# A change to a kernel

A Trainium2 kernel in Tile for eight cores. Each change is traced through the code before it is run; then its result is given, and at the end why.

## The inputs

From the reference program:

~~~python
kernel_name = 'mk_adj_resnorm_d2_adj_r2_7df60a'
~~~

The reference program's inputs, by name, type and shape, before any split over the cores:

~~~text
x: bfloat16 [16, 512, 256]
adj: bfloat16 [16, 512, 512]
L0_gnn_W1: bfloat16 [512, 256]
L0_gnn_b1: bfloat16 [512]
L0_gnn_gamma: bfloat16 [512]
L0_gnn_beta: bfloat16 [512]
L0_gnn_W2: bfloat16 [256, 512]
L0_gnn_b2: bfloat16 [256]
L1_gnn_Wv: bfloat16 [256, 256]
L1_gnn_bv: bfloat16 [256]
L1_gnn_aw: bfloat16 [512, 1]
L1_gnn_ab: bfloat16 [1]
L1_gnn_Wk: bfloat16 [3, 256, 256]
L1_gnn_bk: bfloat16 [3, 256]
~~~

## The kernel

This version passes the check below. Parts that the changes do not touch are left out, as marked.

~~~python
import random
import concourse.bass as bass
import concourse.tile as tile
from concourse import mybir
from concourse.libnrt import PhysicalAddress, get_dma_mask_from_physical, logical_to_physical_core_id
from concourse.masks import make_identity
BF = mybir.dt.bfloat16
F32 = mybir.dt.float32
ALU = mybir.AluOpType
ACTF = mybir.ActivationFunctionType
P = 128
C = 512
D = 256
DH = 512
EPS = 1e-5
NBANK = 7
LAT = {
    ("PE", "ACT"): 197, ("PE", "DVE"): 196, ("PE", "POOL"): 220, ("PE", "PE"): 0,
    ("ACT", "DVE"): 142, ("ACT", "POOL"): 169, ("ACT", "PE"): 163, ("ACT", "ACT"): 143,
    ("DVE", "ACT"): 128, ("DVE", "PE"): 149, ("DVE", "POOL"): 155, ("DVE", "DVE"): 127,
    ("DVE", "IO"): 2600, ("DVE", "SEND"): 0,
    ("POOL", "DVE"): 160, ("POOL", "ACT"): 160, ("POOL", "PE"): 180, ("POOL", "POOL"): 130,
}
TICK = 8192 / 2.4
ENTER = 3060
FILL_TO = 3900
STEPS = 600
class Bank:
    def __init__(self, make):
        self.make = make
        self.tile = None
        self.left = 0
        self.held = False
    @property
    def t(self):
        if self.tile is None:
            self.tile = self.make()
        return self.tile
class Op:
    __slots__ = ("i", "alts", "fn", "r", "w", "preds", "succs", "rank", "bias", "at", "banks", "open")
class Recorder:
    def __init__(self, filler):
        self.ops = []
        self.filler = filler
        self.bias = 0
        self.last_w, self.readers = {}, {}
        self.at = {}
    def __call__(self, eng, cost, fn, r=(), w=(), at=0):
        o = Op()
        o.alts = dict(eng) if isinstance(eng, dict) else {eng: cost}
        o.i, o.fn, o.r, o.w, o.at = len(self.ops), fn, r, w, at
        o.bias, o.preds, o.succs = self.bias, set(), set()
# ... lines 53 to 74 left out
    def length(o):
        return min(
            sum(max(n / 1.95, 27) for n in c) if e == "PE" else c for e, c in o.alts.items()
        )
    def prepare(self):
        for o in reversed(self.ops):
            e = next(iter(o.alts))
            o.rank = self.length(o) + max(
                (
                    self.ops[s].rank + LAT.get((e, next(iter(self.ops[s].alts))), 150)
                    for s in o.succs
                ),
                default=o.bias,
            )
# ... lines 89 to 102 left out
        end = [0.0] * len(ops)
# ... lines 104 to 196 left out
    def improve(self, steps, seed=0, offs=None, limit=None):
        rng = random.Random(seed)
        n = len(self.ops)
        cur = list(offs) if offs else [0] * n
        best = self.run(cur)
        val = best[0] if best else 1e9
        for _ in range(steps):
            c = cur[:]
            if rng.random() < 0.6:
                for _ in range(rng.choice([1, 2, 4])):
                    c[rng.randrange(n)] += int(rng.gauss(0, rng.choice([1000, 4000, 10000])))
            else:
                a, d = rng.randrange(n), int(rng.gauss(0, 5000))
                for i in range(a, min(n, a + rng.choice([5, 15, 40]))):
                    c[i] += d
            got = self.run(c)
            if got and got[0] <= val:
                val, cur, best = got[0], c, got
        return cur, best
    def schedule(self):
        self.prepare()
        _, best = self.improve(STEPS)
        return best[1]
def input_shard_spec() -> dict[str, tuple]:
    return {
        "x": (("core_a", "core_b", "hbm"), None, None),
        "adj": (("core_a", "core_b", "hbm"), None, None),
    }
def dve(n, mode=1, ptr=0, psum=False):
    return n * 1.0417 / mode + (65 if psum else 69) + 60 * ptr
def act(n, ap=0, sb=False):
    return n / 1.2 + (93 if sb else 51) + (93 if ap else 0)
def kernel(tc: tile.TileContext, ins: dict, outs: list) -> None:
    nc = tc.nc
    out = outs[0][:]
    x, adj = ins["x"][:], ins["adj"][:]
    V, S, G, T = nc.vector, nc.scalar, nc.gpsimd, nc.tensor
# ... lines 234 to 239 left out
    ):
        S.preload_act_table_set("natural_log_exp_and_others")
        def mk(shape, dt, name):
            return Bank(lambda: ps.tile(shape, dt, tag="bank", name=name))
        def bank(name):
            return mk([P, 512], F32, name)
        def bank2(name):
            return mk([P, 2, 256], F32, name)
        def bankT(name):
            return mk([P, 2, C], BF, name)
        def tiny(name, n=4):
            return mk([P, n], F32, name)
        warm = cst.tile([P, 512], BF, name="warm")
        V.memset(warm[:], 0.0)
        ident = cst.tile([P, P], BF, name="ident")
        make_identity(nc, ident[:])
        ones = cst.tile([P, P], BF, name="ones")
        V.memset(ones[:], 1.0)
        inv = cst.tile([P, P], BF, name="inv")
        V.memset(inv[:], 1.0 / DH)
        ident2 = cst.tile([P, P], BF, name="ident2")
        junk = pj_.tile([P, 512], F32, name="junk")
        A, X = [], []
        for g in range(2):
            A.append(wk.tile([P, 4, C], BF, tag="A", name=f"A{g}"))
            X.append(wk.tile([P, 4, D], BF, tag="X", name=f"X{g}"))
        av = [adj[g].rearrange("(b p) e -> p b e", p=P) for g in range(2)]
        xv = [x[g].rearrange("(b p) e -> p b e", p=P) for g in range(2)]
        w1r = cst.tile([P, 4, D], BF, name="w1r")
        w2r = cst.tile([P, 2, DH], BF, name="w2r")
        vrow = cst.tile([18, P], BF, name="vrow")
        w0 = cst.tile([P, 2, D], BF, name="w0")
        w12 = cst.tile([P, 2, 2, D], BF, name="w12")
        b2B = cst.tile([P, D], BF, name="b2B")
        wv = cst.tile([P, 2, D], BF, name="wv")
        epsc = cst.tile([P, 1], F32, name="epsc")
        V.memset(epsc[:], EPS)
        abB = cst.tile([P, 1], BF, name="abB")
        bk = cst.tile([3, D], BF, name="bk")
        every = cst.tile([P, 7, 2, 4, D], BF, name="every")
        R = Recorder(lambda: T.matmul(junk[:], warm[:, 0:P], warm[:], start=True, stop=True))
        clock = [9750.0]
        def load(eng, key, o, i, kb):
            eng.dma_start(out=o, in_=i)
            clock[0] += max(60, kb * 1024 / 330)
            R.at[key] = clock[0] + 950
        def colv(nm):
            return ins[nm][:].rearrange("(b p) -> b p", p=P)
        for h in range(2):
            eng = nc.sync if h == 0 else nc.scalar
            load(eng, ("A", 0, h), A[0][:, 2 * h : 2 * h + 2, :], av[0][:, 2 * h : 2 * h + 2, :], 256)
        load(nc.sync, ("X", 0), X[0][:], xv[0], 256)
        load(nc.scalar, ("w1r",), w1r[:], ins["L0_gnn_W1"][:].rearrange("(b p) d -> p b d", p=P), 256)
        for i, nm in enumerate(("L0_gnn_b1", "L0_gnn_gamma", "L0_gnn_beta")):
            load(nc.sync, ("vrow", i), vrow[4 * i : 4 * i + 4, :], colv(nm), 1)
        load(nc.sync, ("vrow", 3), vrow[12:16, :], ins["L1_gnn_aw"][:].rearrange("(b p) o -> b (p o)", p=P), 1)
        load(nc.sync, ("vrow", 4), vrow[16:18, :], colv("L1_gnn_bv"), 1)
        for h in range(2):
            load(nc.sync, ("A", 1, h), A[1][:, 2 * h : 2 * h + 2, :], av[1][:, 2 * h : 2 * h + 2, :], 256)
        load(nc.sync, ("X", 1), X[1][:], xv[1], 256)
        load(nc.sync, ("w2r",), w2r[:], ins["L0_gnn_W2"][:].rearrange("(b p) d -> p b d", p=P), 256)
        load(nc.sync, ("b2B",), b2B[:], ins["L0_gnn_b2"][:].partition_broadcast(P), 64)
        load(nc.sync, ("wv",), wv[:], ins["L1_gnn_Wv"][:].rearrange("(b p) d -> p b d", p=P), 128)
        load(nc.sync, ("abB",), abB[:], ins["L1_gnn_ab"][:].partition_broadcast(P), 1)
        for k in range(2):
            load(nc.sync, ("w12", k), w12[:, :, k, :], ins["L1_gnn_Wk"][k + 1].rearrange("(b p) d -> p b d", p=P), 128)
        load(nc.sync, ("w0",), w0[:], ins["L1_gnn_Wk"][0].rearrange("(b p) d -> p b d", p=P), 128)
        load(nc.sync, ("bk",), bk[:], ins["L1_gnn_bk"][:], 2)
        def mms(o, pairs, tail=True):
            n = len(pairs)
            for i, (l, r) in enumerate(pairs):
                T.matmul(o, l, r, start=i == 0, stop=i == n - 1)
        b2h = cst.tile([P, D], BF, name="b2h")
        vcol = cst.tile([P, 12], F32, name="vcol")
        w1t = cst.tile([P, 2, DH], BF, name="w1t")
        w2t = cst.tile([P, 4, D], BF, name="w2t")
        wg = cst.tile([P, 4, D], BF, name="wg")
        wc = cst.tile([P, 4, D], BF, name="wc")
        wcm = cst.tile([P, 2, D], F32, name="wcm")
        vcb = cst.tile([P, 18], BF, name="vcb")
        cc = cst.tile([P, 1], F32, name="cc")
        vv = cst.tile([P, 2, 2], BF, name="vv")
        wvT = cst.tile([P, 2, D], BF, name="wvT")
        def evac(n, dst, src, rk, wk_, sb_bytes=4):
            R(
                {"ACT": act(n), "DVE": dve(n, 2 if sb_bytes == 2 else 1, psum=True)}, None,
                lambda e: (S.copy(dst, src()) if e == "ACT" else V.tensor_copy(dst, src())), rk, wk_,
            )
        R("DVE", dve(128, 4), lambda: V.tensor_scalar(ident2[:], ident[:], 2.0, None, ALU.mult), (), ("id2",), 11200)
        R("DVE", dve(256, 4), lambda: V.tensor_scalar(b2h[:], b2B[:], 0.5, None, ALU.mult), (("b2B",),), ("b2h",))
# ... lines 330 to 333 left out
        )
        R("DVE", dve(18, psum=True), lambda: V.tensor_copy(vcol[:], pv.t[:, 0:12]), (pv,), ("vcol",))
        R("DVE", dve(18, psum=True), lambda: V.tensor_copy(vcb[:], pv.t[:]), (pv,), ("vcb",))
        p1 = mk([P, 2, DH], BF, "pw1")
        def f():
            for db in range(2):
                for hb in range(4):
                    T.transpose(p1.t[:, db, hb * P : (hb + 1) * P], w1r[:, hb, db * P : (db + 1) * P], ident[:])
        R("PE", (P,) * 8, f, (("w1r",),), (p1,))
        evac(1024, w1t[:], lambda: p1.t[:], (p1,), ("w1t",), 2)
        p2 = mk([P, 4, D], BF, "pw2")
        def f():
            for hb in range(4):
                for ob in range(2):
                    T.transpose(p2.t[:, hb, ob * P : (ob + 1) * P], w2r[:, ob, hb * P : (hb + 1) * P], ident[:])
        R("PE", (P,) * 8, f, (("w2r",),), (p2,))
        evac(1024, w2t[:], lambda: p2.t[:], (p2,), ("w2t",), 2)
        def wprep(hb):
            R(
                "DVE", dve(256, 4, 1),
                lambda: V.tensor_scalar(wg[:, hb, :], w2t[:, hb, :], vcol[:, 4 + hb : 5 + hb], None, ALU.mult),
                ("w2t", "vcol"), (("wg", hb),),
            )
        for hb in range(4):
            wprep(hb)
        pm = bank2("pm")
        R(
# ... lines 361 to 363 left out
        R(
            "PE", (256,) * 4,
            lambda: mms(
                pm.t[:, 1, :],
                [(vcb[:, 8 + hb : 9 + hb].to_broadcast([P, P]), w2t[:, hb, :]) for hb in range(4)],
            ),
            ("vcb", "w2t"), (pm,),
        )
        evac(512, wcm[:], lambda: pm.t[:], (pm,), ("wcm",))
        R(
            "DVE", dve(1024),
            lambda: V.tensor_tensor(wc[:], wg[:], wcm[:, 0, :].unsqueeze(1).to_broadcast([P, 4, D]), ALU.subtract),
            ("wcm",), ("wc",),
        )
        pw = mk([P, 2, D], BF, "pwv")
        def f():
            for ob in range(2):
                for db in range(2):
                    T.transpose(pw.t[:, ob, db * P : (db + 1) * P], wv[:, db, ob * P : (ob + 1) * P], ident[:])
        R("PE", (P,) * 4, f, (("wv",),), (pw,))
        evac(512, wvT[:], lambda: pw.t[:], (pw,), ("wvT",), 2)
        pvv = mk([P, 2, 2], F32, "pvv")
        def f():
            for k in range(2):
                for db in range(2):
                    mms(
                        pvv.t[:, k, db : db + 1],
                        [(wvT[:, ob, db * P : (db + 1) * P], vcb[:, 12 + 2 * k + ob : 13 + 2 * k + ob]) for ob in range(2)],
                    )
        R("PE", (1,) * 8, f, ("wvT", "vcb"), (pvv,))
        R("DVE", 70, lambda: V.tensor_copy(vv[:], pvv.t[:]), (pvv,), ("vv",))
        pcc = mk([P, 1], F32, "pcc")
        R(
            "PE", (1,) * 4,
# ... lines 398 to 407 left out
        R("DVE", 70, lambda: V.tensor_tensor(cc[:], pcc.t[:], abB[:], ALU.add), (pcc, ("abB",)), ("cc",))
        def rstd_of(var_ap, rk, name, n, wkey):
            ln = sml.tile([P, n], F32, name=name + "l")
            r = sml.tile([P, n], F32, name=name + "r")
            R("ACT", 190, lambda: S.activation(ln[:], var_ap, ACTF.Ln, bias=epsc[:]), rk, ((wkey, "l"),))
            R("ACT", 95, lambda: S.activation(r[:], ln[:], ACTF.Exp, scale=-0.5), ((wkey, "l"),), (wkey,))
            return r
        def row_broadcast(g, col, ckey, name):
            pb = bank(name + "ps")
            def f():
                for cb in range(4):
                    T.matmul(
                        pb.t[:, cb * P : (cb + 1) * P], col[:, cb : cb + 1].to_broadcast([P, P]), ident[:],
                        start=True, stop=True,
                    )
            R("PE", (P,) * 4, f, (ckey,), (pb,))
            r = wk.tile([P, C], BF, name=name)
            evac(512, r[:], lambda: pb.t[:], (pb,), ((name, g),))
            return r
        def graph(g):
            a, xt = A[g], X[g]
            K = lambda *k: (g, *k)
            Q = range(4)
            H = wk.tile([P, 4, C], BF, name="H")
            AT = wk.tile([P, 4, C], BF, name="AT")
            HT = wk.tile([P, 4, C], BF, name="HT")
            HU = wk.tile([P, 4, C], BF, name="HU")
            Gs = wk.tile([P, 4, C], BF, name="Gs")
            xb = wk.tile([P, 4, D], BF, name="xb")
            def mask(h):
                sl = slice(2 * h, 2 * h + 2)
                R(
                    "DVE", dve(1024, 4),
                    lambda: V.tensor_scalar(H[:, sl, :], a[:, sl, :], 0.0, None, ALU.not_equal),
                    (("A", g, h),), (K("H", h),),
                )
            def tra(h):
                pt = mk([P, 4, 2 * P], BF, "pt")
                def f():
                    for e in Q:
                        for c in range(2):
                            cb = 2 * h + c
                            T.transpose(pt.t[:, e, c * P : (c + 1) * P], a[:, cb, e * P : (e + 1) * P], ident[:])
                R("PE", (P,) * 8, f, (("A", g, h),), (pt,))
                evac(1024, AT[:, :, h * 2 * P : (h + 1) * 2 * P], lambda: pt.t[:], (pt,), (K("AT", h),), 2)
            for h in range(2):
                mask(h)
                tra(h)
            R(
                "POOL", 2071,
                lambda: G.tensor_tensor(xb[:], xt[:], b2h[:].unsqueeze(1).to_broadcast([P, 4, D]), ALU.add),
                (("X", g), "b2h"), (K("xb"),),
            )
            pd = tiny("pdeg")
            def f():
                for eb in Q:
                    mms(pd.t[:, eb : eb + 1], [(H[:, cb, eb * P : (eb + 1) * P], ones[:, 0:1]) for cb in Q])
            R("PE", (1,) * 16, f, (K("H", 0), K("H", 1)), (pd,))
            be0 = sml.tile([P, 4], F32, name="be0")
            be = sml.tile([P, 4], F32, name="be")
            R("DVE", 70, lambda: V.tensor_scalar(be0[:], pd.t[:], 1.0, None, ALU.max), (pd,), (K("be0"),))
            R("DVE", 94, lambda: V.reciprocal(be[:], be0[:]), (K("be0"),), (K("be"),))
            def hu(eb):
                R(
                    "DVE", dve(512, 4),
                    lambda: V.tensor_scalar(HU[:, eb, :], AT[:, eb, :], 0.0, None, ALU.not_equal),
                    (K("AT", 0), K("AT", 1)), (K("HU", eb),),
                )
            def ht(eb):
                R(
                    "DVE", dve(512, 4, 1),
                    lambda: V.tensor_scalar(HT[:, eb, :], HU[:, eb, :], be[:, eb : eb + 1], None, ALU.mult),
                    (K("HU", eb), K("be")), (K("HT", eb),),
                )
            for eb in Q:
                hu(eb)
            for eb in Q:
                ht(eb)
            HTs = tuple(K("HT", eb) for eb in Q)
            HUs = tuple(K("HU", eb) for eb in Q)
            pn = tiny("pnode")
            def f():
                for cb in Q:
                    mms(pn.t[:, cb : cb + 1], [(HU[:, eb, cb * P : (cb + 1) * P], AT[:, eb, 0:1]) for eb in Q])
            R("PE", (1,) * 16, f, (*HUs, K("AT", 0)), (pn,))
            dn0 = sml.tile([P, 4], F32, name="dn0")
            dn1 = sml.tile([P, 4], F32, name="dn1")
            dn = sml.tile([P, 4], BF, name="dn")
            R("DVE", 70, lambda: V.tensor_scalar(dn0[:], pn.t[:], 1.2e-38, None, ALU.max), (pn,), (K("dn0"),))
# ... lines 497 to 503 left out
            def gmat(cb):
                p = bank("pg")
                R(
                    "PE", (512,) * 4,
                    lambda: mms(p.t[:], [(HT[:, eb, cb * P : (cb + 1) * P], HU[:, eb, :]) for eb in Q]),
                    (*HTs, *HUs), (p,),
                )
                R(
                    "DVE", dve(512, psum=True), lambda: V.tensor_tensor(Gs[:, cb, :], p.t[:], dB[:], ALU.mult),
                    (p, ("dB", g)), (K("Gs", cb),),
                )
            for cb in Q:
                gmat(cb)
            GS = tuple(K("Gs", cb) for cb in Q)
            P2 = wk.tile([P, 2, C], BF, name="P2")
            def conv1(db):
                p = bank("p2")
                R(
                    "PE", (512,) * 4,
                    lambda: mms(p.t[:], [(xt[:, cb, db * P : (db + 1) * P], Gs[:, cb, :]) for cb in Q]),
                    (("X", g), *GS), (p,),
                )
                evac(512, P2[:, db, :], lambda: p.t[:], (p,), (K("P2", db),))
            conv1(0)
            conv1(1)
            rT = wk.tile([P, 4, C], BF, name="rT")
            sq = wk.tile([P, 4, C], BF, name="sq")
            def hidden(hb):
                p = bank("p3")
                R(
                    "PE", (512,) * 2,
                    lambda: mms(p.t[:], [(w1t[:, db, hb * P : (hb + 1) * P], P2[:, db, :]) for db in range(2)]),
                    ("w1t", K("P2", 0), K("P2", 1)), (p,),
                )
                R(
                    "ACT", act(512, 1),
                    lambda: S.activation(rT[:, hb, :], p.t[:], ACTF.Relu, bias=vcol[:, hb : hb + 1]),
                    (p, "vcol"), (K("rT", hb),),
# ... lines 542 to 544 left out
                    lambda e: (V if e == "DVE" else G).tensor_tensor(
                        sq[:, hb, :], rT[:, hb, :], rT[:, hb, :], ALU.mult
                    ),
# ... lines 548 to 551 left out
            pst = tiny("pst", 8)
            def stat(src, nm, off):
                def f():
                    for cb in Q:
                        mms(
                            pst.t[:, off + cb : off + cb + 1],
                            [(src[:, hb, cb * P : (cb + 1) * P], inv[:, 0:1]) for hb in Q],
                        )
                R("PE", (1,) * 16, f, tuple(K(nm, hb) for hb in Q), (pst,))
            stat(rT, "rT", 0)
            stat(sq, "sq", 4)
            mm_ = sml.tile([P, 4], F32, name="mm")
            mx = sml.tile([P, 4], F32, name="mx")
            var = sml.tile([P, 4], F32, name="var")
            R("ACT", 95, lambda: S.activation(mm_[:], pst.t[:, 0:4], ACTF.Square), (pst,), (K("mm"),))
            R("DVE", 73, lambda: V.tensor_tensor(mx[:], pst.t[:, 4:8], mm_[:], ALU.max), (pst, K("mm")), (K("mx"),))
            R("DVE", 73, lambda: V.tensor_tensor(var[:], mx[:], mm_[:], ALU.subtract), (K("mx"),), (K("var"),))
            rs = rstd_of(var[:], (K("var"),), "rs", 4, K("rs"))
            hw = wk.tile([P, 4, D], BF, name="hw")
# ... lines 571 to 586 left out
            s6 = sml.tile([P, 4, 6], F32, name="s6")
            mv = sml.tile([P, 4, 2], F32, name="mv")
            x1 = wk.tile([P, 4, D], BF, name="x1")
            x1T = wk.tile([P, 2, C], BF, name="x1T")
            def conv2(cb):
# ... lines 592 to 604 left out
                nm = sml.tile([P, 1], F32, name=f"nm{cb}")
# ... lines 606 to 616 left out
                def f():
                    for db in range(2):
                        T.transpose(pt.t[:, db, :], x1[:, cb, db * P : (db + 1) * P], ident[:])
# ... lines 620 to 625 left out
            def f():
                for cb in Q:
                    mms(
                        pj.t[:, cb : cb + 1],
                        [(x1T[:, db, cb * P : (cb + 1) * P], vv[:, 0, db : db + 1]) for db in range(2)],
                    )
            R("PE", (1,) * 8, f, (*xT, "vv"), (pj,))
            sj = sml.tile([P, 4], F32, name="sj")
            sj2 = sml.tile([P, 4], F32, name="sj2")
            R("DVE", 130, lambda: V.tensor_scalar(sj[:], pj.t[:], cc[:], None, ALU.add), (pj, "cc"), (K("sj"),))
            R(
                "DVE", 130, lambda: V.tensor_scalar(sj2[:], pj.t[:], cc[:], 0.2, ALU.add, ALU.mult),
# ... lines 638 to 646 left out
            ex = wk.tile([P, 4, C], BF, name="ex")
            ey = wk.tile([P, 4, C], BF, name="ey")
            def att(jb):
                R(
                    "ACT", act(512, 1),
                    lambda: S.activation(ex[:, jb, :], pi.t[:], ACTF.Exp, bias=sj[:, jb : jb + 1]),
                    (pi, K("sj")), (K("ex", jb),),
                )
                R(
                    "ACT", act(512, 1),
                    lambda: S.activation(ey[:, jb, :], pi.t[:], ACTF.Exp, bias=sj2[:, jb : jb + 1], scale=0.2),
                    (pi, K("sj2")), (K("ey", jb),),
                )
                R(
                    {"DVE": dve(512, 2), "POOL": 1083}, None,
                    lambda e: (V if e == "DVE" else G).tensor_tensor(
                        ex[:, jb, :], ex[:, jb, :], ey[:, jb, :], ALU.max
                    ),
                    (K("ey", jb),), (K("ex", jb),),
                )
                R(
                    "DVE", dve(512, 2),
                    lambda: V.tensor_tensor(ex[:, jb, :], ex[:, jb, :], AT[:, jb, :], ALU.mult),
                    (K("AT", 0), K("AT", 1)), (K("ex", jb),),
                )
            for jb in Q:
                att(jb)
            exs = tuple(K("ex", jb) for jb in Q)
            UA = wk.tile([P, 4, 2 * D], BF, name="UA")
            def hop0(cb):
                p = bank("p7")
                R(
                    "PE", (512,) * 2,
                    lambda: mms(
                        p.t[:],
                        [
                            (x1T[:, db, cb * P : (cb + 1) * P], w12[:, db, :, :].rearrange("p k d -> p (k d)"))
                            for db in range(2)
                        ],
                    ),
                    (K("x1T", cb), ("w12", 0), ("w12", 1)), (p,),
                )
                evac(512, UA[:, cb, :], lambda: p.t[:], (p,), (K("UA", cb),))
            for cb in Q:
                hop0(cb)
            prs = tiny("prs")
            def f():
                for ib in Q:
                    mms(prs.t[:, ib : ib + 1], [(ex[:, jb, ib * P : (ib + 1) * P], ones[:, 0:1]) for jb in Q])
            R("PE", (1,) * 16, f, exs, (prs,))
            q0 = sml.tile([P, 4], F32, name="q0")
            q = sml.tile([P, 4], F32, name="q")
            R("DVE", 70, lambda: V.tensor_scalar(q0[:], prs.t[:], 1e-12, None, ALU.add), (prs,), (K("q0"),))
            R("DVE", 94, lambda: V.reciprocal(q[:], q0[:]), (K("q0"),), (K("q"),))
            qb = sml.tile([P, 4], BF, name="qb")
            R("DVE", 70, lambda: V.tensor_copy(qb[:], q[:]), (K("q"),), (K("qb"),))
            qB = row_broadcast(g, qb, K("qb"), "qB")
            tT = wk.tile([P, 4, C], BF, name="tT")
            def norm_t(jb):
                R(
                    {"DVE": dve(512, 2), "POOL": 1083}, None,
                    lambda e: (V if e == "DVE" else G).tensor_tensor(tT[:, jb, :], ex[:, jb, :], qB[:], ALU.mult),
                    (K("ex", jb), ("qB", g)), (K("tT", jb),),
                )
            for jb in Q:
                norm_t(jb)
            Z = wk.tile([P, 4, D], BF, name="Z")
            def hop1(ib):
                sl = slice(ib * P, (ib + 1) * P)
                p = mk([P, D], F32, "p8")
                R(
                    "PE", (256,) * 4, lambda: mms(p.t[:], [(ex[:, jb, sl], UA[:, jb, D:]) for jb in Q]),
                    (*exs, *(K("UA", jb) for jb in Q)), (p,),
                )
                R(
                    "DVE", dve(256, 1, 1, True),
                    lambda: V.scalar_tensor_tensor(
                        Z[:, ib, :], p.t[:], q[:, ib : ib + 1], UA[:, ib, 0:D], ALU.mult, ALU.add
                    ),
                    (p, K("q"), K("UA", ib)), (K("Z", ib),),
                )
# ... lines 728 to 730 left out
            def hop2(ib):
                sl = slice(ib * P, (ib + 1) * P)
                p = mk([P, D], F32, "p9")
                s7 = sml.tile([P, 6], F32, name=f"s7{ib}")
                mv2 = sml.tile([P, 2], F32, name=f"mv2{ib}")
                t2 = wk.tile([P, D], BF, name=f"t2{ib}")
                o = wk.tile([P, D], BF, name=f"o{ib}")
                os_.append(o)
                R(
                    "PE", (256,) * 7,
                    lambda: mms(
                        p.t[:],
                        [(x1T[:, db, sl], w0[:, db, :]) for db in range(2)]
                        + [(ones[0:3, :], bk[:])]
                        + [(tT[:, jb, sl], Z[:, jb, :]) for jb in Q],
                    ),
                    (*xT, ("w0",), ("bk",), *(K("tT", jb) for jb in Q), *(K("Z", jb) for jb in Q)), (p,),
                )
                R(
                    "DVE", dve(256, psum=True),
                    lambda: V.scalar_tensor_tensor(t2[:], p.t[:], 0.0, x1[:, ib, :], ALU.max, ALU.add),
                    (p, K("x1", ib)), (K("t2", ib),),
                )
                R("DVE", dve(256), lambda: V.bn_stats(s7[:], t2[:]), (K("t2", ib),), (K("s7", ib),))
                R("DVE", 75, lambda: V.bn_aggr(mv2[:], s7[:]), (K("s7", ib),), (K("mv2", ib),))
                r2 = rstd_of(mv2[:, 1:2], (K("mv2", ib),), f"r2{ib}", 1, K("r2", ib))
                R(
                    "DVE", dve(256, 4, 2),
                    lambda: V.tensor_scalar(o[:], t2[:], mv2[:, 0:1], r2[:], ALU.subtract, ALU.mult),
                    (K("t2", ib), K("mv2", ib), K("r2", ib)), (K("o", ib),),
                )
            for ib in Q:
                hop2(ib)
            return os_
        with tc.collective(replica_groups=[list(range(8))], shared_outs=[every[:]], sems=8) as cl:
            ov = out.rearrange("(r g) (b p) d -> p r g b d", g=2, p=P)
            def send(g, os_):
                for arm in tc.SwitchCoreId([mybir.EngineType.Pool, mybir.EngineType.SP]):
                    rank = arm.logical % 8
                    base = arm.logical - rank
                    def phys(r):
                        return logical_to_physical_core_id(base + r, arm.node_id_4, trn_type="TRN2")
                    root = phys(0)
                    if rank:
                        pa = PhysicalAddress.from_phys(root, node_id=arm.node_id_4)
                        for ib in range(4):
                            cl.remote_dma(
                                every[:, rank - 1, g, ib, :], os_[ib][:], remote_sem=cl.sems[4 * g + ib],
                                pid=pa.pnc, routing_id=pa.rid,
                                dma_engine_mask=get_dma_mask_from_physical(arm.pa.phys, root),
                            )
                    else:
                        if g == 0:
                            cl.wait_entry_barrier(synchronizes=[every[:]])
                        n = sum(get_dma_mask_from_physical(phys(r), root).bit_count() for r in range(1, 8))
                        for ib in range(4):
                            land = every[:, :, g, ib, :]
                            cl.wait_inc(cl.sems[4 * g + ib], n, acquire=[land])
                            nc.sync.dma_start(out=ov[:, 0, g, ib, :], in_=os_[ib][:])
                            nc.sync.dma_start(out=ov[:, 1:8, g, ib, :], in_=land)
            for g in range(2):
                R.bias = 6000 if g == 0 else 0
                os_ = graph(g)
                for ib in range(4):
                    R("IO", 1456, None, ((g, "o", ib),), (("io", g, ib),))
                R("SEND", 1, lambda g=g, os_=os_: send(g, os_), tuple((g, "o", ib) for ib in range(4)), (("sent", g),))
            order = R.schedule()
            with tc.manual_schedule():
                for i, eng in order:
                    if i is None:
                        R.filler()
# ... lines 802 to 808 left out
~~~

## The check

Each version is built for the chip and then run in the instruction-level simulator with its race detector on. The run must end, and the outputs must be finite and agree with the reference within bounds. A version can fail by a data race, a semaphore race, a deadlock, NaN or inf, wrong values, a read of memory that it has not written, or a refusal by the build. The simulator fills memory that was never written with NaN and refuses most reads of bytes that still belong to an earlier tile. Tile gives a tile its slot at its first write; tiles of one tag take their slots in the order in which the code first writes them, while other ready work may be reordered; a deadlock over slots is found when the kernel is built. The race detector takes semaphore waits and drains, with what follows from them, as order. Queue order serves between TensorE's matmuls and transposes, except in the row-tile case below; on another engine it does not order a compute instruction's write after an earlier compute instruction's read, whatever the distance. It also counts as data races, when nothing orders them, two engines on one PSUM bank and 32-partition quadrant, reads included; two matmuls from different row tiles of one tiling mode into one bank and quadrant; and two Pool instructions in which different Q7 cores both read or both write the same 16 partitions, the cores being counted from each operand's start partition. A wait on an engine's compute instruction covers its earlier compute instructions. Most reads of SBUF or PSUM bytes last written under another tensor's name are refused, padding included.

## Change 1, to the kernel above

~~~diff
--- before.py
+++ after.py
@@ -1,4 +1,5 @@
 import random
+from contextlib import ExitStack
 import concourse.bass as bass
 import concourse.tile as tile
 from concourse import mybir
@@ -216,6 +217,7 @@
     def schedule(self):
         self.prepare()
         _, best = self.improve(STEPS)
+        self.end = best[2]
         return best[1]
 def input_shard_spec() -> dict[str, tuple]:
     return {
@@ -259,19 +261,18 @@
         V.memset(inv[:], 1.0 / DH)
         ident2 = cst.tile([P, P], BF, name="ident2")
         junk = pj_.tile([P, 512], F32, name="junk")
-        A, X = [], []
+        AT, X = [], []
         for g in range(2):
-            A.append(wk.tile([P, 4, C], BF, tag="A", name=f"A{g}"))
+            AT.append(wk.tile([P, 4, C], BF, tag="AT", name=f"AT{g}"))
             X.append(wk.tile([P, 4, D], BF, tag="X", name=f"X{g}"))
-        av = [adj[g].rearrange("(b p) e -> p b e", p=P) for g in range(2)]
         xv = [x[g].rearrange("(b p) e -> p b e", p=P) for g in range(2)]
-        w1r = cst.tile([P, 4, D], BF, name="w1r")
-        w2r = cst.tile([P, 2, DH], BF, name="w2r")
+        w1t = cst.tile([P, 2, DH], BF, name="w1t")
+        w2t = cst.tile([P, 4, D], BF, name="w2t")
+        wvT = cst.tile([P, 2, D], BF, name="wvT")
         vrow = cst.tile([18, P], BF, name="vrow")
         w0 = cst.tile([P, 2, D], BF, name="w0")
         w12 = cst.tile([P, 2, 2, D], BF, name="w12")
         b2B = cst.tile([P, D], BF, name="b2B")
-        wv = cst.tile([P, 2, D], BF, name="wv")
         epsc = cst.tile([P, 1], F32, name="epsc")
         V.memset(epsc[:], EPS)
         abB = cst.tile([P, 1], BF, name="abB")
@@ -285,24 +286,27 @@
             R.at[key] = clock[0] + 950
         def colv(nm):
             return ins[nm][:].rearrange("(b p) -> b p", p=P)
+        def load_t(key, o, i, tiles):
+            nc.sync.dma_start_transpose(out=o, in_=i)
+            clock[0] += tiles * 14
+            R.at[key] = clock[0] + 950
         for h in range(2):
-            eng = nc.sync if h == 0 else nc.scalar
-            load(eng, ("A", 0, h), A[0][:, 2 * h : 2 * h + 2, :], av[0][:, 2 * h : 2 * h + 2, :], 256)
-        load(nc.sync, ("X", 0), X[0][:], xv[0], 256)
-        load(nc.scalar, ("w1r",), w1r[:], ins["L0_gnn_W1"][:].rearrange("(b p) d -> p b d", p=P), 256)
+            load_t(("AT", 0, h), AT[0][:, 2 * h : 2 * h + 2, :], adj[0][:, h * 2 * P : (h + 1) * 2 * P], 64)
+        load(nc.scalar, ("X", 0), X[0][:], xv[0], 256)
         for i, nm in enumerate(("L0_gnn_b1", "L0_gnn_gamma", "L0_gnn_beta")):
-            load(nc.sync, ("vrow", i), vrow[4 * i : 4 * i + 4, :], colv(nm), 1)
+            load(nc.scalar, ("vrow", i), vrow[4 * i : 4 * i + 4, :], colv(nm), 1)
+        load_t(("w1t",), w1t[:], ins["L0_gnn_W1"][:], 64)
+        load_t(("w2t",), w2t[:], ins["L0_gnn_W2"][:], 64)
+        load_t(("AT", 1, 0), AT[1][:], adj[1], 128)
+        R.at["AT", 1, 1] = R.at["AT", 1, 0]
+        load_t(("wvT",), wvT[:], ins["L1_gnn_Wv"][:], 32)
         load(nc.sync, ("vrow", 3), vrow[12:16, :], ins["L1_gnn_aw"][:].rearrange("(b p) o -> b (p o)", p=P), 1)
         load(nc.sync, ("vrow", 4), vrow[16:18, :], colv("L1_gnn_bv"), 1)
-        for h in range(2):
-            load(nc.sync, ("A", 1, h), A[1][:, 2 * h : 2 * h + 2, :], av[1][:, 2 * h : 2 * h + 2, :], 256)
         load(nc.sync, ("X", 1), X[1][:], xv[1], 256)
-        load(nc.sync, ("w2r",), w2r[:], ins["L0_gnn_W2"][:].rearrange("(b p) d -> p b d", p=P), 256)
         load(nc.sync, ("b2B",), b2B[:], ins["L0_gnn_b2"][:].partition_broadcast(P), 64)
-        load(nc.sync, ("wv",), wv[:], ins["L1_gnn_Wv"][:].rearrange("(b p) d -> p b d", p=P), 128)
         load(nc.sync, ("abB",), abB[:], ins["L1_gnn_ab"][:].partition_broadcast(P), 1)
         for k in range(2):
-            load(nc.sync, ("w12", k), w12[:, :, k, :], ins["L1_gnn_Wk"][k + 1].rearrange("(b p) d -> p b d", p=P), 128)
+            load(nc.sync, ("w12", k), w12[:, :, k, :], ins["L1_gnn_Wk"][2 - k].rearrange("(b p) d -> p b d", p=P), 128)
         load(nc.sync, ("w0",), w0[:], ins["L1_gnn_Wk"][0].rearrange("(b p) d -> p b d", p=P), 128)
         load(nc.sync, ("bk",), bk[:], ins["L1_gnn_bk"][:], 2)
         def mms(o, pairs, tail=True):
@@ -311,15 +315,12 @@
                 T.matmul(o, l, r, start=i == 0, stop=i == n - 1)
         b2h = cst.tile([P, D], BF, name="b2h")
         vcol = cst.tile([P, 12], F32, name="vcol")
-        w1t = cst.tile([P, 2, DH], BF, name="w1t")
-        w2t = cst.tile([P, 4, D], BF, name="w2t")
         wg = cst.tile([P, 4, D], BF, name="wg")
         wc = cst.tile([P, 4, D], BF, name="wc")
         wcm = cst.tile([P, 2, D], F32, name="wcm")
         vcb = cst.tile([P, 18], BF, name="vcb")
         cc = cst.tile([P, 1], F32, name="cc")
         vv = cst.tile([P, 2, 2], BF, name="vv")
-        wvT = cst.tile([P, 2, D], BF, name="wvT")
         def evac(n, dst, src, rk, wk_, sb_bytes=4):
             R(
                 {"ACT": act(n), "DVE": dve(n, 2 if sb_bytes == 2 else 1, psum=True)}, None,
@@ -334,25 +335,11 @@
         )
         R("DVE", dve(18, psum=True), lambda: V.tensor_copy(vcol[:], pv.t[:, 0:12]), (pv,), ("vcol",))
         R("DVE", dve(18, psum=True), lambda: V.tensor_copy(vcb[:], pv.t[:]), (pv,), ("vcb",))
-        p1 = mk([P, 2, DH], BF, "pw1")
-        def f():
-            for db in range(2):
-                for hb in range(4):
-                    T.transpose(p1.t[:, db, hb * P : (hb + 1) * P], w1r[:, hb, db * P : (db + 1) * P], ident[:])
-        R("PE", (P,) * 8, f, (("w1r",),), (p1,))
-        evac(1024, w1t[:], lambda: p1.t[:], (p1,), ("w1t",), 2)
-        p2 = mk([P, 4, D], BF, "pw2")
-        def f():
-            for hb in range(4):
-                for ob in range(2):
-                    T.transpose(p2.t[:, hb, ob * P : (ob + 1) * P], w2r[:, ob, hb * P : (hb + 1) * P], ident[:])
-        R("PE", (P,) * 8, f, (("w2r",),), (p2,))
-        evac(1024, w2t[:], lambda: p2.t[:], (p2,), ("w2t",), 2)
         def wprep(hb):
             R(
                 "DVE", dve(256, 4, 1),
                 lambda: V.tensor_scalar(wg[:, hb, :], w2t[:, hb, :], vcol[:, 4 + hb : 5 + hb], None, ALU.mult),
-                ("w2t", "vcol"), (("wg", hb),),
+                (("w2t",), "vcol"), (("wg", hb),),
             )
         for hb in range(4):
             wprep(hb)
@@ -367,7 +354,7 @@
                 pm.t[:, 1, :],
                 [(vcb[:, 8 + hb : 9 + hb].to_broadcast([P, P]), w2t[:, hb, :]) for hb in range(4)],
             ),
-            ("vcb", "w2t"), (pm,),
+            ("vcb", ("w2t",)), (pm,),
         )
         evac(512, wcm[:], lambda: pm.t[:], (pm,), ("wcm",))
         R(
@@ -375,13 +362,6 @@
             lambda: V.tensor_tensor(wc[:], wg[:], wcm[:, 0, :].unsqueeze(1).to_broadcast([P, 4, D]), ALU.subtract),
             ("wcm",), ("wc",),
         )
-        pw = mk([P, 2, D], BF, "pwv")
-        def f():
-            for ob in range(2):
-                for db in range(2):
-                    T.transpose(pw.t[:, ob, db * P : (db + 1) * P], wv[:, db, ob * P : (ob + 1) * P], ident[:])
-        R("PE", (P,) * 4, f, (("wv",),), (pw,))
-        evac(512, wvT[:], lambda: pw.t[:], (pw,), ("wvT",), 2)
         pvv = mk([P, 2, 2], F32, "pvv")
         def f():
             for k in range(2):
@@ -390,7 +370,7 @@
                         pvv.t[:, k, db : db + 1],
                         [(wvT[:, ob, db * P : (db + 1) * P], vcb[:, 12 + 2 * k + ob : 13 + 2 * k + ob]) for ob in range(2)],
                     )
-        R("PE", (1,) * 8, f, ("wvT", "vcb"), (pvv,))
+        R("PE", (1,) * 8, f, (("wvT",), "vcb"), (pvv,))
         R("DVE", 70, lambda: V.tensor_copy(vv[:], pvv.t[:]), (pvv,), ("vv",))
         pcc = mk([P, 1], F32, "pcc")
         R(
@@ -425,53 +405,31 @@
             evac(512, r[:], lambda: pb.t[:], (pb,), ((name, g),))
             return r
         def graph(g):
-            a, xt = A[g], X[g]
+            at, xt = AT[g], X[g]
             K = lambda *k: (g, *k)
             Q = range(4)
-            H = wk.tile([P, 4, C], BF, name="H")
-            AT = wk.tile([P, 4, C], BF, name="AT")
             HT = wk.tile([P, 4, C], BF, name="HT")
             HU = wk.tile([P, 4, C], BF, name="HU")
             Gs = wk.tile([P, 4, C], BF, name="Gs")
             xb = wk.tile([P, 4, D], BF, name="xb")
-            def mask(h):
-                sl = slice(2 * h, 2 * h + 2)
-                R(
-                    "DVE", dve(1024, 4),
-                    lambda: V.tensor_scalar(H[:, sl, :], a[:, sl, :], 0.0, None, ALU.not_equal),
-                    (("A", g, h),), (K("H", h),),
-                )
-            def tra(h):
-                pt = mk([P, 4, 2 * P], BF, "pt")
-                def f():
-                    for e in Q:
-                        for c in range(2):
-                            cb = 2 * h + c
-                            T.transpose(pt.t[:, e, c * P : (c + 1) * P], a[:, cb, e * P : (e + 1) * P], ident[:])
-                R("PE", (P,) * 8, f, (("A", g, h),), (pt,))
-                evac(1024, AT[:, :, h * 2 * P : (h + 1) * 2 * P], lambda: pt.t[:], (pt,), (K("AT", h),), 2)
-            for h in range(2):
-                mask(h)
-                tra(h)
             R(
                 "POOL", 2071,
                 lambda: G.tensor_tensor(xb[:], xt[:], b2h[:].unsqueeze(1).to_broadcast([P, 4, D]), ALU.add),
                 (("X", g), "b2h"), (K("xb"),),
             )
-            pd = tiny("pdeg")
-            def f():
-                for eb in Q:
-                    mms(pd.t[:, eb : eb + 1], [(H[:, cb, eb * P : (eb + 1) * P], ones[:, 0:1]) for cb in Q])
-            R("PE", (1,) * 16, f, (K("H", 0), K("H", 1)), (pd,))
+            dg = sml.tile([P, 4], F32, name="dg")
             be0 = sml.tile([P, 4], F32, name="be0")
             be = sml.tile([P, 4], F32, name="be")
-            R("DVE", 70, lambda: V.tensor_scalar(be0[:], pd.t[:], 1.0, None, ALU.max), (pd,), (K("be0"),))
-            R("DVE", 94, lambda: V.reciprocal(be[:], be0[:]), (K("be0"),), (K("be"),))
             def hu(eb):
                 R(
                     "DVE", dve(512, 4),
-                    lambda: V.tensor_scalar(HU[:, eb, :], AT[:, eb, :], 0.0, None, ALU.not_equal),
-                    (K("AT", 0), K("AT", 1)), (K("HU", eb),),
+                    lambda: V.tensor_scalar(HU[:, eb, :], at[:, eb, :], 0.0, None, ALU.not_equal),
+                    (("AT", g, eb // 2),), (K("HU", eb),),
+                )
+                R(
+                    "ACT", act(512, sb=True) + 93,
+                    lambda: S.activation(HT[:, eb, :], HU[:, eb, :], ACTF.Copy, accum_out=dg[:, eb : eb + 1]),
+                    (K("HU", eb),), (K("HT", eb), K("dg", eb)),
                 )
             def ht(eb):
                 R(
@@ -481,6 +439,8 @@
                 )
             for eb in Q:
                 hu(eb)
+            R("DVE", 70, lambda: V.tensor_scalar(be0[:], dg[:], 1.0, None, ALU.max), tuple(K("dg", eb) for eb in Q), (K("be0"),))
+            R("DVE", 94, lambda: V.reciprocal(be[:], be0[:]), (K("be0"),), (K("be"),))
             for eb in Q:
                 ht(eb)
             HTs = tuple(K("HT", eb) for eb in Q)
@@ -488,8 +448,8 @@
             pn = tiny("pnode")
             def f():
                 for cb in Q:
-                    mms(pn.t[:, cb : cb + 1], [(HU[:, eb, cb * P : (cb + 1) * P], AT[:, eb, 0:1]) for eb in Q])
-            R("PE", (1,) * 16, f, (*HUs, K("AT", 0)), (pn,))
+                    mms(pn.t[:, cb : cb + 1], [(HU[:, eb, cb * P : (cb + 1) * P], at[:, eb, 0:1]) for eb in Q])
+            R("PE", (1,) * 16, f, (*HUs, ("AT", g, 0), ("AT", g, 1)), (pn,))
             dn0 = sml.tile([P, 4], F32, name="dn0")
             dn1 = sml.tile([P, 4], F32, name="dn1")
             dn = sml.tile([P, 4], BF, name="dn")
@@ -533,7 +493,7 @@
                 R(
                     "PE", (512,) * 2,
                     lambda: mms(p.t[:], [(w1t[:, db, hb * P : (hb + 1) * P], P2[:, db, :]) for db in range(2)]),
-                    ("w1t", K("P2", 0), K("P2", 1)), (p,),
+                    (("w1t",), K("P2", 0), K("P2", 1)), (p,),
                 )
                 R(
                     "ACT", act(512, 1),
@@ -658,72 +618,64 @@
                     (pi, K("sj2")), (K("ey", jb),),
                 )
                 R(
+                    "DVE", dve(512, 2),
+                    lambda: V.tensor_tensor(ex[:, jb, :], ex[:, jb, :], ey[:, jb, :], ALU.max),
+                    (K("ey", jb),), (K("ex", jb),),
+                )
+                R(
                     {"DVE": dve(512, 2), "POOL": 1083}, None,
                     lambda e: (V if e == "DVE" else G).tensor_tensor(
-                        ex[:, jb, :], ex[:, jb, :], ey[:, jb, :], ALU.max
+                        ex[:, jb, :], ex[:, jb, :], at[:, jb, :], ALU.mult
                     ),
-                    (K("ey", jb),), (K("ex", jb),),
-                )
-                R(
-                    "DVE", dve(512, 2),
-                    lambda: V.tensor_tensor(ex[:, jb, :], ex[:, jb, :], AT[:, jb, :], ALU.mult),
-                    (K("AT", 0), K("AT", 1)), (K("ex", jb),),
+                    (("AT", g, jb // 2),), (K("ex", jb),),
                 )
             for jb in Q:
                 att(jb)
             exs = tuple(K("ex", jb) for jb in Q)
-            UA = wk.tile([P, 4, 2 * D], BF, name="UA")
+            U = wk.tile([P, 4, 2, 260], BF, name="U")
+            R("POOL", 150, lambda: G.memset(U[:, :, 0, 256:257], 1.0), (), (K("U1"),))
+            A0 = wk.tile([P, 4, D], F32, name="A0")
             def hop0(cb):
-                p = bank("p7")
+                p, p0 = bank2("p7"), mk([P, D], F32, "p70")
+                sl = slice(cb * P, (cb + 1) * P)
                 R(
                     "PE", (512,) * 2,
+                    lambda: mms(p.t[:], [(x1T[:, db, sl], w12[:, db, :, :]) for db in range(2)]),
+                    (K("x1T", cb), ("w12", 0), ("w12", 1)), (p,),
+                )
+                evac(512, U[:, cb, :, 0:D], lambda: p.t[:], (p,), (K("U", cb),))
+                R(
+                    "PE", (256,) * 3,
                     lambda: mms(
-                        p.t[:],
-                        [
-                            (x1T[:, db, cb * P : (cb + 1) * P], w12[:, db, :, :].rearrange("p k d -> p (k d)"))
-                            for db in range(2)
-                        ],
+                        p0.t[:], [(x1T[:, db, sl], w0[:, db, :]) for db in range(2)] + [(ones[0:3, :], bk[:])]
                     ),
-                    (K("x1T", cb), ("w12", 0), ("w12", 1)), (p,),
-                )
-                evac(512, UA[:, cb, :], lambda: p.t[:], (p,), (K("UA", cb),))
+                    (K("x1T", cb), ("w0",), ("bk",)), (p0,),
+                )
+                evac(256, A0[:, cb, :], lambda: p0.t[:], (p0,), (K("A0", cb),))
             for cb in Q:
                 hop0(cb)
-            prs = tiny("prs")
-            def f():
-                for ib in Q:
-                    mms(prs.t[:, ib : ib + 1], [(ex[:, jb, ib * P : (ib + 1) * P], ones[:, 0:1]) for jb in Q])
-            R("PE", (1,) * 16, f, exs, (prs,))
             q0 = sml.tile([P, 4], F32, name="q0")
             q = sml.tile([P, 4], F32, name="q")
-            R("DVE", 70, lambda: V.tensor_scalar(q0[:], prs.t[:], 1e-12, None, ALU.add), (prs,), (K("q0"),))
-            R("DVE", 94, lambda: V.reciprocal(q[:], q0[:]), (K("q0"),), (K("q"),))
-            qb = sml.tile([P, 4], BF, name="qb")
-            R("DVE", 70, lambda: V.tensor_copy(qb[:], q[:]), (K("q"),), (K("qb"),))
-            qB = row_broadcast(g, qb, K("qb"), "qB")
-            tT = wk.tile([P, 4, C], BF, name="tT")
-            def norm_t(jb):
-                R(
-                    {"DVE": dve(512, 2), "POOL": 1083}, None,
-                    lambda e: (V if e == "DVE" else G).tensor_tensor(tT[:, jb, :], ex[:, jb, :], qB[:], ALU.mult),
-                    (K("ex", jb), ("qB", g)), (K("tT", jb),),
-                )
-            for jb in Q:
-                norm_t(jb)
             Z = wk.tile([P, 4, D], BF, name="Z")
             def hop1(ib):
                 sl = slice(ib * P, (ib + 1) * P)
-                p = mk([P, D], F32, "p8")
-                R(
-                    "PE", (256,) * 4, lambda: mms(p.t[:], [(ex[:, jb, sl], UA[:, jb, D:]) for jb in Q]),
-                    (*exs, *(K("UA", jb) for jb in Q)), (p,),
-                )
+                p = mk([P, 257], F32, "p8")
+                R(
+                    "PE", (257,) * 4, lambda: mms(p.t[:], [(ex[:, jb, sl], U[:, jb, 0, 0:257]) for jb in Q]),
+                    (*exs, K("U1"), *(K("U", jb) for jb in Q)), (p,),
+                )
+                c1 = slice(ib, ib + 1)
+                R(
+                    "DVE", 70, lambda: V.tensor_scalar(q0[:, c1], p.t[:, 256:257], 1e-12, None, ALU.add),
+                    (p,), (K("q0", ib),),
+                )
+                R("DVE", 77, lambda: V.reciprocal(q[:, c1], q0[:, c1]), (K("q0", ib),), (K("q", ib),))
                 R(
                     "DVE", dve(256, 1, 1, True),
                     lambda: V.scalar_tensor_tensor(
-                        Z[:, ib, :], p.t[:], q[:, ib : ib + 1], UA[:, ib, 0:D], ALU.mult, ALU.add
+                        Z[:, ib, :], p.t[:, 0:D], q[:, c1], U[:, ib, 1, 0:D], ALU.mult, ALU.add
                     ),
-                    (p, K("q"), K("UA", ib)), (K("Z", ib),),
+                    (p, K("q", ib), K("U", ib)), (K("Z", ib),),
                 )
             for ib in Q:
                 hop1(ib)
@@ -735,36 +687,47 @@
                 mv2 = sml.tile([P, 2], F32, name=f"mv2{ib}")
                 t2 = wk.tile([P, D], BF, name=f"t2{ib}")
                 o = wk.tile([P, D], BF, name=f"o{ib}")
-                os_.append(o)
-                R(
-                    "PE", (256,) * 7,
-                    lambda: mms(
-                        p.t[:],
-                        [(x1T[:, db, sl], w0[:, db, :]) for db in range(2)]
-                        + [(ones[0:3, :], bk[:])]
-                        + [(tT[:, jb, sl], Z[:, jb, :]) for jb in Q],
+                t1 = wk.tile([P, D], F32, tag="t1", name=f"t1{ib}")
+                R(
+                    "PE", (256,) * 4, lambda: mms(p.t[:], [(ex[:, jb, sl], Z[:, jb, :]) for jb in Q]),
+                    (*exs, *(K("Z", jb) for jb in Q)), (p,),
+                )
+                R(
+                    "DVE", dve(256, 1, 1, True),
+                    lambda: V.scalar_tensor_tensor(
+                        t1[:], p.t[:], q[:, ib : ib + 1], A0[:, ib, :], ALU.mult, ALU.add
                     ),
-                    (*xT, ("w0",), ("bk",), *(K("tT", jb) for jb in Q), *(K("Z", jb) for jb in Q)), (p,),
-                )
-                R(
-                    "DVE", dve(256, psum=True),
-                    lambda: V.scalar_tensor_tensor(t2[:], p.t[:], 0.0, x1[:, ib, :], ALU.max, ALU.add),
-                    (p, K("x1", ib)), (K("t2", ib),),
+                    (p, K("q", ib), K("A0", ib)), (K("t1", ib % 2),),
+                )
+                R(
+                    "DVE", dve(256),
+                    lambda: V.scalar_tensor_tensor(t2[:], t1[:], 0.0, x1[:, ib, :], ALU.max, ALU.add),
+                    (K("t1", ib % 2), K("x1", ib)), (K("t2", ib),),
                 )
                 R("DVE", dve(256), lambda: V.bn_stats(s7[:], t2[:]), (K("t2", ib),), (K("s7", ib),))
                 R("DVE", 75, lambda: V.bn_aggr(mv2[:], s7[:]), (K("s7", ib),), (K("mv2", ib),))
                 r2 = rstd_of(mv2[:, 1:2], (K("mv2", ib),), f"r2{ib}", 1, K("r2", ib))
-                R(
+                op = R(
                     "DVE", dve(256, 4, 2),
                     lambda: V.tensor_scalar(o[:], t2[:], mv2[:, 0:1], r2[:], ALU.subtract, ALU.mult),
                     (K("t2", ib), K("mv2", ib), K("r2", ib)), (K("o", ib),),
                 )
+                os_.append((op.i, ib, o))
             for ib in Q:
                 hop2(ib)
             return os_
-        with tc.collective(replica_groups=[list(range(8))], shared_outs=[every[:]], sems=8) as cl:
+        if True:
             ov = out.rearrange("(r g) (b p) d -> p r g b d", g=2, p=P)
+            stack, cls = ExitStack(), []
+            def open_collective():
+                cls.append(
+                    stack.enter_context(
+                        tc.collective(replica_groups=[list(range(8))], shared_outs=[every[:]], sems=8)
+                    )
+                )
             def send(g, os_):
+                cl = cls[0]
+                os_ = [(ib, o) for _, ib, o in sorted(os_, key=lambda v: R.end[v[0]])]
                 for arm in tc.SwitchCoreId([mybir.EngineType.Pool, mybir.EngineType.SP]):
                     rank = arm.logical % 8
                     base = arm.logical - rank
@@ -773,9 +736,9 @@
                     root = phys(0)
                     if rank:
                         pa = PhysicalAddress.from_phys(root, node_id=arm.node_id_4)
-                        for ib in range(4):
+                        for ib, o in os_:
                             cl.remote_dma(
-                                every[:, rank - 1, g, ib, :], os_[ib][:], remote_sem=cl.sems[4 * g + ib],
+                                every[:, rank - 1, g, ib, :], o[:], remote_sem=cl.sems[4 * g + ib],
                                 pid=pa.pnc, routing_id=pa.rid,
                                 dma_engine_mask=get_dma_mask_from_physical(arm.pa.phys, root),
                             )
@@ -783,19 +746,22 @@
                         if g == 0:
                             cl.wait_entry_barrier(synchronizes=[every[:]])
                         n = sum(get_dma_mask_from_physical(phys(r), root).bit_count() for r in range(1, 8))
-                        for ib in range(4):
+                        for ib, o in os_:
                             land = every[:, :, g, ib, :]
                             cl.wait_inc(cl.sems[4 * g + ib], n, acquire=[land])
-                            nc.sync.dma_start(out=ov[:, 0, g, ib, :], in_=os_[ib][:])
+                            nc.sync.dma_start(out=ov[:, 0, g, ib, :], in_=o[:])
                             nc.sync.dma_start(out=ov[:, 1:8, g, ib, :], in_=land)
+            R.bias = 0
             for g in range(2):
                 R.bias = 6000 if g == 0 else 0
                 os_ = graph(g)
+                if g == 0:
+                    R("POOL", 500, open_collective, ((0, "x1", 0),), (("coll",),))
                 for ib in range(4):
                     R("IO", 1456, None, ((g, "o", ib),), (("io", g, ib),))
-                R("SEND", 1, lambda g=g, os_=os_: send(g, os_), tuple((g, "o", ib) for ib in range(4)), (("sent", g),))
+                R("SEND", 1, lambda g=g, os_=os_: send(g, os_), (("coll",), *((g, "o", ib) for ib in range(4))), (("sent", g),))
             order = R.schedule()
-            with tc.manual_schedule():
+            with stack, tc.manual_schedule():
                 for i, eng in order:
                     if i is None:
                         R.filler()
~~~

### Trace

1. Diff in order.
 - `ExitStack` is imported, and `self.end = best[2]` is stored in `schedule`.
 - `A`, `w1r`, `w2r` and `wv` go. `AT` (tag "AT", two tiles of [P,4,512]), `w1t`, `w2t` and `wvT` are now DMA destinations.
 - `load_t` issues transposing DMAs on `nc.sync`; X[0] and three vrow loads move to `nc.scalar`; `w12` takes `Wk[2 - k]`.
 - The PE transposes and banks p1, p2, pw, pt are removed, and keys become tuples.
 - `H` and `pdeg` go; an ACT copy with `accum_out=dg` gives the degree, using HT as scratch.
 - In `att`, max is fixed on DVE and the multiply may go to POOL.
 - `UA` becomes `U` [P,4,2,260] with a column of ones; `A0` is new; `prs`, `qB` and `tT` go.
 - `hop1` uses a [P,257] bank; `hop2` adds `t1` with tag "t1".
 - The collective opens late through a recorded POOL op, and sends are sorted by `R.end`.

2. Transposed shapes. `AT[0][:, 2h:2h+2, :]` is [128,2,512]; its source `adj[0][:, h*256:(h+1)*256]` is [512,256], whose transpose is 256 x 512, in two blocks of 128. For h=1 this gives blocks 2 and 3, columns 256 to 511. AT[1] takes all four blocks. The old `tra` put a[c, e] at partition e, block e//128, column c: the same layout. `w1t` [128,2,512] from W1 [512,256] matches the old w1t[d, db, h]. `w2t` [128,4,256] comes from W2 [256,512]. For `wvT`, the old `pw.t[:, ob, db*P...]` transposes rows db, columns ob, hence wvT[o, ob, d] = Wv[d, o]: the plain transpose.

3. Are transposing DMAs legal here? The Trainium skill's DMA page asks for HWDGE, an SBUF destination, 2-byte elements, partition counts in multiples of 16, 32-byte alignment and no accumulation. The issuing engine is sync and the tiles are BF. The old HWDGE loads into BF tiles could not cast, so the sources are bf16. Block offsets are 1024-byte multiples. The row counts 512 and 256 are multiples of 16. Could two transpose streams corrupt each other? Every `load_t` uses `nc.sync`, so there is one stream. `nc.scalar` carries only plain copies.

4. Who writes the moved names before their readers? `AT[g]`, `w1t`, `w2t` and `wvT` are written by the DMAs traced before the recorded operations. The keys (("w2t",), ("AT", g, eb // 2)) drive the scheduler's model; Tile derives the semaphores from the tiles. `R.at["AT", 1, 1]` is copied from half 0, so both keys exist for g=1. `hu(3)` reads block 3, key half 1, correct because halves are now by e block. `pn` reads blocks 0 to 3, column 0, with both keys.

5. Degree. `S.activation(HT[:, eb, :], HU[:, eb, :], ACTF.Copy, accum_out=dg[:, eb : eb + 1])` sums HU over c for each e, in fp32. The old value was the sum over c of H[c,e]: equal. Counts up to 512 are exact. The four columns of dg are all written before `be0`, which lists all four keys. HT holds a scratch copy and is then overwritten by `ht(eb)`, which lists the same key in w and reads `be`, itself later than all four copies. The ACT write and the DVE write are ordered by Tile. No PSUM bank is involved. Copy is in every table set, so the active set does not matter.

6. Weights for hops. k=0 now loads Wk[2], k=1 loads Wk[1]. `p.t` is [P,2,256] fp32, exactly 2048 bytes, and `w12[:, db, :, :]` is [P,2,256]. U[..,0,..] is the Wk[2] product and U[..,1,..] the Wk[1] product. `hop1` multiplies ex by U[...,0,...] and adds U[:, ib, 1, 0:D]. The old code multiplied by `UA[:, jb, D:]` (Wk[2]) and added `UA[:, ib, 0:D]` (Wk[1]). Consistent.

7. Is column 256 written before the matmul? `G.memset(U[:, :, 0, 256:257], 1.0)` fills four columns, jb 0 to 3, in SBUF; hop1's reads list K("U1"). The read 0:257 spans 0:256 from the evacuation and 256 from the memset; the padding 257:260 is never read. The output is 257*4 = 1028 bytes, inside a bank. Column 256 is the sum over j of ex[j,i], which is the old `prs`. q0 and q per ib follow with keys of their own; each uses one PSUM input.

8. Does removing tT keep the value? Old: sum over j of ex[j,i] q[i] Z[j], plus x1 W0, plus bk. New: `t1 = p * q + A0`, with A0 = x1 W0 + bk in fp32. Equal up to rounding, and better rounded. `t2 = max(t1,0) + x1` has SBUF inputs in one quadrant, all starting at partition 0. A0 blocks 0 to 3 are all written by hop0 with keys K("A0", cb).

9. Attention multiply on POOL: ex and at are SBUF, start partition 0, so each core keeps its own 16 partitions. ex is in place through key ex, and Tile adds waits for DVE to POOL.

10. Slots for t1. There are eight tiles under one tag. The wk `bufs` line is left out, but the up-front loads of both graphs suggest at least two. Within a graph, key `ib % 2` makes write 2 follow the read of 0, and write 3 the read of 1: at most two live. Across graphs the keys differ, so a g=1 write placed while two g=0 tiles are live would wait for a later DVE read: a deadlock at build. Each t1 is read by the next DVE operation of its chain, and g=0 has a bias of 6000, so its hop2 runs well before that of g=1. Possible, not shown.

11. PSUM use. hop0 now opens two banks per cb through `mk`, counted by the recorder like others; removed banks lower the pressure. Space in SBUF falls: per graph 4160 + 4096 are added while H, the old A, tT and UA at 4096 each go.

12. Collective. `open_collective` appends to `cls`; SEND reads ("coll",), so `cls[0]` exists before either send. The context opens inside manual_schedule, and `with stack, tc.manual_schedule()` closes the schedule first, then the collective. The Trainium skill does not say whether that nesting is accepted. The transposes precede it in tracing; Tile serializes transposes against remote-DMA sends. Sorting by `R.end` reorders tiles but each keeps `cl.sems[4 * g + ib]` and its landing block, so wait and increment still pair, with n unchanged.

13. `op = R(...)` needs `__call__` to return its Op, and `best[2]` needs a third result from `run`. Both bodies are left out; not guessed.

14. Weighing. No certain fault appears in layouts, keys, bank sizes or sums. What remains is the t1 slot count across graphs, the late collective, and the unseen return values. The riskiest new access is the matmul read of `U[:, jb, 0, 0:257]`, closed by the memset under key K("U1"). The forecast is a pass.

Verdict before the run: it passes the check (chance of passing: 70 in 100).

### Result

The version passed the check.

## Why change 1 passed

A near version read memory that it had not written, or went out of bounds:

~~~text
concourse.bass_interp.WorkerFailure: Worker process crashed during simulation: 1 (exit code 1), 2 (exit code 1), 3 (exit code 1), 4 (exit code 1), 5 (exit code 1), 6 (exit code 1), 7 (exit code 1), 8 (exit code 1)
Worker 1 raised RuntimeError: Attempt to read data for sbuf tensor dg_170 (id: 38) accessed memory that's uninitialized
(The other workers' errors are in this exception's `raised`, and on stderr.)
~~~

From that version to this one:

~~~diff
--- before.py
+++ after.py
@@ -421,6 +421,4 @@
             be0 = sml.tile([P, 4], F32, name="be0")
             be = sml.tile([P, 4], F32, name="be")
-            R("DVE", 70, lambda: V.tensor_scalar(be0[:], dg[:], 1.0, None, ALU.max), tuple(K("dg", eb) for eb in Q), (K("be0"),))
-            R("DVE", 94, lambda: V.reciprocal(be[:], be0[:]), (K("be0"),), (K("be"),))
             def hu(eb):
                 R(
@@ -442,4 +440,6 @@
             for eb in Q:
                 hu(eb)
+            R("DVE", 70, lambda: V.tensor_scalar(be0[:], dg[:], 1.0, None, ALU.max), tuple(K("dg", eb) for eb in Q), (K("be0"),))
+            R("DVE", 94, lambda: V.reciprocal(be[:], be0[:]), (K("be0"),), (K("be"),))
             for eb in Q:
                 ht(eb)
~~~

The change makes a VectorE operation read an ACT accumulator. `S.activation(..., accum_out=dg[:, eb : eb + 1])` writes one column of `dg` per `hu(eb)`, and `V.tensor_scalar(be0[:], dg[:], 1.0, None, ALU.max)` reads all four. The passing code records that reader, and the reciprocal behind it, after `for eb in Q: hu(eb)` and before `ht(eb)`.

The near version records both before the loop, with the same key tuple `tuple(K("dg", eb) for eb in Q)`. Its run stops with "Attempt to read data for sbuf tensor dg_170 (id: 38) accessed memory that's uninitialized". No other lines differ, so listing the keys does not by itself protect the read; its place after the writers is needed too. The recorder keeps `self.last_w` and `self.readers`. Likely, a key with no earlier writer gives the reader no predecessor, and the later ACT write is ordered only after the read; the body of `__call__` is left out, so this mechanism is inferred. Tile's dependencies follow the order in which the kernel emits accesses, so it cannot add a missing writer in front.

With the reader recorded after the loop, four writes to `dg` precede `be0`, then `be`, then `ht`. The rule that a never-written read is refused comes from the check's description and the message.

On a chip. No chip run of this version is shown, and a pass in the simulator leaves that open.

The trace in hindsight. The forecast was right. Step 5 decided it, but leans on `be0`, "which lists all four keys"; the near version lists the same four and fails. What counts besides the keys is that the reader is recorded after the `hu` loop, which step 5 never says.

False: step 3, "Block offsets are 1024-byte multiples". That holds for `AT` and `w1t`; the blocks of `w2t` and `wvT` are 256 bf16 elements, 512 bytes, which is still a multiple of 32. False: step 7, "each uses one PSUM input". Only `q0` reads `p.t[:, 256:257]`; `q` is the reciprocal of `q0[:, c1]` in SBUF. Step 11's "4160 + 4096 are added" leaves out `t1`, 1024 bytes per slot, and its list of what goes leaves out `qB`, also 1024: 9280 against 17408 removed, so the fall stands.

The pass settles the `t1` slot doubt of step 10 for the schedule built, the late collective and nesting of step 12, and the unseen `__call__` and `run` results of step 13. Steps 10 and 13 rested on left-out lines.

To carry over. When a recorded operation reads a small tile filled by a loop of `accum_out` writes, check that it is recorded after that loop; naming the right keys does not help if no writer has been recorded yet.
